# A change to a kernel

A Trainium2 kernel in raw Bass. Each change is traced through the code before it is run; then its result is given, and at the end why.

## The inputs

From the reference program:

~~~python
kernel_name = 'mk_seq_preln_d4_jaxref_r8_d91d40'
~~~

The reference program's inputs, by name, type and shape:

~~~text
L0_attn_x: float32 [4, 512, 128]
L0_attn_w_qkv: float32 [384, 128]
L0_attn_w_o: float32 [128, 128]
L0_ffn_q_node_w: float32 [15, 128]
L0_ffn_q_node_b: float32 [15]
L0_ffn_q_w1: float32 [16, 128, 64]
L0_ffn_q_b1: float32 [16, 64]
L0_ffn_q_w2: float32 [16, 64, 128]
L0_ffn_q_b2: float32 [16, 128]
L0_ffn_k_node_w: float32 [15, 128]
L0_ffn_k_node_b: float32 [15]
L0_ffn_k_w1: float32 [16, 128, 64]
L0_ffn_k_b1: float32 [16, 64]
L0_ffn_k_w2: float32 [16, 64, 128]
L0_ffn_k_b2: float32 [16, 128]
L0_ffn_v_node_w: float32 [15, 128]
L0_ffn_v_node_b: float32 [15]
L0_ffn_v_w1: float32 [16, 128, 64]
L0_ffn_v_b1: float32 [16, 64]
L0_ffn_v_w2: float32 [16, 64, 128]
L0_ffn_v_b2: float32 [16, 128]
L1_attn_Wq: float32 [128, 128]
L1_attn_Wk: float32 [128, 128]
L1_attn_Wv: float32 [128, 128]
L1_attn_Wout: float32 [128, 128]
L1_attn_bout: float32 [128]
L1_ffn_router_w: float32 [128, 16]
L1_ffn_router_b: float32 [16]
L1_ffn_w_gate: float32 [16, 128, 176]
L1_ffn_w_up: float32 [16, 128, 176]
L1_ffn_w_down: float32 [16, 176, 128]
L1_ffn_sw_gate: float32 [128, 176]
L1_ffn_sw_up: float32 [128, 176]
L1_ffn_sw_down: float32 [176, 128]
L2_attn_in_proj_w: float32 [256, 128]
L2_attn_conv_w: float32 [128, 1, 4]
L2_attn_conv_b: float32 [128]
L2_attn_x_proj_w: float32 [33, 128]
L2_attn_dt_proj_w: float32 [128, 1]
L2_attn_dt_proj_b: float32 [128]
L2_attn_A_log: float32 [128, 16]
L2_attn_out_proj_w: float32 [128, 128]
L2_ffn_Wg: float32 [128, 8]
L2_ffn_W1: float32 [8, 128, 256]
L2_ffn_W2: float32 [8, 128, 256]
L2_ffn_W3: float32 [8, 256, 128]
L3_attn_W_in: float32 [128, 128]
L3_attn_b_in: float32 [128]
L3_attn_W_gx: float32 [128, 128]
L3_attn_b_gx: float32 [128]
L3_attn_W_ga: float32 [128, 128]
L3_attn_b_ga: float32 [128]
L3_attn_a_param: float32 [128]
L3_attn_W_out: float32 [128, 128]
L3_attn_b_out: float32 [128]
L3_ffn_weight: float32 [8, 128, 128]
L3_ffn_bias: float32 [8, 128]
L3_ffn_router_weight: float32 [8, 128]
L3_ffn_router_bias: float32 [8]
~~~

## The kernel

This version passes the check below. Parts that the changes do not touch are left out, as marked.

~~~python
from contextlib import ExitStack
import numpy as np
import concourse.bass as bass
from concourse import mybir
F32 = mybir.dt.float32
BF16 = mybir.dt.bfloat16
U32 = mybir.dt.uint32
ALU = mybir.AluOpType
ACT = mybir.ActivationFunctionType
AX = mybir.AxisListType
P = 128
D = 128
NB, S = 4, 512
TT = S // P
NT = NB * TT
NTOK = NB * S
EPS = 1e-5
DEPTH, LEAF_W = 4, 64
LEAVES, NODES = 2 ** DEPTH, 2 ** DEPTH - 1
HCH = LEAVES * LEAF_W // P
OFF_PATH = 2.0 ** 60
SCALE0 = float(np.float32(1.0) / np.sqrt(D).astype(np.float32))
HEADS, DH = 16, 8
SCALE1 = float(DH ** (-0.25))
GROUPS = HEADS // 4
PARTS = 3
MROW = PARTS * PARTS * DH
KSTACK = 96
E1, F1, K1 = 16, 176, 2
F1R = F1 - P
CAP = int(np.ceil(1.25 * NTOK * K1 / E1))
NPAIR = E1 // 2
PT = 2 * CAP // P
SKIP = float(1 << 20)
NSTATE, DCONV = 16, 4
E2, H2 = 8, 256
E3 = 8
TREES = ("q", "k", "v")
# ... lines 39 to 67 left out
    before = np.triu(np.ones((P, P), np.float32), 1)
# ... lines 69 to 74 left out
def build(nc, a, out, upto=99):
    with ExitStack() as ctx:
        held = {}
        ctx.enter_context(nc.allow_non_contiguous_dma(reason="a bias goes one element to a partition"))
        def sb(name, shape, dt=F32):
            return ctx.enter_context(nc.sbuf_tensor("sb_" + name, shape, dt))
        def sem(name):
            if name not in held:
                held[name] = ctx.enter_context(nc.semaphore(name))
            return held[name]
        psum = ctx.enter_context(nc.psum_tensor("psum", [P, 8, S], F32))
# ... lines 86 to 88 left out
        sumrow, before, iota = sb("sumrow", [P, 4]), sb("before", [P, P], BF16), sb("iota", [P, 16])
# ... lines 90 to 99 left out
        WIDE = sb("wide", [P, 6 * LEAVES * LEAF_W])
# ... lines 101 to 122 left out
        dt_w, dt_b = sb("dt_w", [P, 1]), sb("dt_b", [P, 1])
        a_neg = sb("a_neg", [P, NSTATE])
        dt_rep = sb("dt_rep", [P, P])
        wg2 = sb("wg2", [P, E2])
        W_IN, W_GX, W_GA, W_OUT = range(4)
# ... lines 128 to 142 left out
        SCR = 15360
        scr = sb("scr", [P, SCR])
        def view(at, n, dt=F32):
            return scr[:, at:at + n] if dt is F32 else scr[:, at:at + n].bitcast(dt)
# ... lines 147 to 151 left out
        lt = view(10756, S)
        part_r, part_b = view(12288, S)[0:2 * NSTATE], view(12800, S // 2, BF16)[0:2 * NSTATE]
        hidden = view(0, HCH * S).rearrange("p (c s) -> p c s", c=HCH)
        qT0, kT0, v0 = view(4096, S), view(4608, S), view(5120, S)
# ... lines 156 to 175 left out
        def by_expert(at):
            return view(at, NT * E1).rearrange("p (t e) -> p t e", t=NT)
        def by_choice(n, dt=F32):
            return view(5632 + n * K1 * NT, K1 * NT, dt).rearrange("p (k t) -> p k t", k=K1)
# ... lines 180 to 196 left out
        def batches(at):
            return view(at, NB * S).rearrange("p (b s) -> p b s", b=NB)
        def ring(at, n):
            return view(at, n * S).rearrange("p (r s) -> p r s", r=n)
# ... lines 201 to 203 left out
        RB, RC = 4, 4
# ... lines 205 to 209 left out
        q_bounce = nc.dram_tensor("q_bounce", [HEADS, PARTS, DH, S], BF16, kind="Internal").ap()
        k_bounce = nc.dram_tensor("k_bounce", [HEADS, PARTS, DH, S], BF16, kind="Internal").ap()
        expert_in = nc.dram_tensor("expert_in", [E1 * CAP, D], F32, kind="Internal").ap()
        expert_out = nc.dram_tensor("expert_out", [E1 * CAP, D], F32, kind="Internal").ap()
        x_ready, ln_done = sem("x_ready"), sem("ln_done")
        GTILES = 4 * TT
        STACKS, BOUNCES = 16 * PARTS * (1 + PARTS), 16 * 2 * PARTS
        stacked, max_stacked = ([sem(f"{n}{g}") for g in range(GROUPS)] for n in ("stacked", "max_stacked"))
        PAIR_LOADS = 16 * 5
# ... lines 219 to 221 left out
        def x_before(stage):
            return NB * (stage + 1)
        def outs_before(stage):
            return NB * (FFN0, FFN1, ATTN2, ATTN3).index(stage)
        setup = sem("setup")
        SETUP = ("eye_b", "hid1", "logits1", "chosen1", "places1", "dt_rep", "a_neg", "xpad", "logits2", "apar", "apar_8", "apar_16", "logits3", "wparts")
        def turn(k, b):
            return b + NB * (k - 1)
        def run_tiles(engine, steps):
            per = 2 * PT
            def turn_of(u, begin):
                for c in range(per):
                    for k, step in enumerate(steps):
                        if step is None:
                            continue
                        if c >= k:
                            step(u, c - k, per * u + c - k, begin)
                        elif not begin:
                            step(u - 1, per + c - k, per * (u - 1) + per + c - k, False)
            turn_of(0, True)
# ... lines 242 to 265 left out
            def column(name):
                return a[name].rearrange("(n o) -> n o", o=1)
            def load(group, dst, src):
                sp.dma_start(dst, src).then_inc(sem(group), 16)
# ... lines 270 to 309 left out
            def bounce(b):
                sp.wait_ge(sem("kparts_ready"), b + 1)
                for i in range(PARTS):
                    sp.dma_start(q_bounce[:, i], qparts[:, i, :]).then_inc(sem("bounced"), 16)
                    sp.dma_start(k_bounce[:, i], kparts[:, i, :]).then_inc(sem("bounced"), 16)
                sp.wait_ge(sem("bounced"), (b + 1) * BOUNCES)
            def stack(b, g):
                hs = slice(4 * g, 4 * g + 4)
                for j in range(PARTS):
                    rows_j = slice(PARTS * DH * j, PARTS * DH * (j + 1))
                    sp.dma_start(qstack[rows_j, hs, :], q_bounce[hs].rearrange("h i d s -> (i d) h s")).then_inc(stacked[g], 16)
                    for i in range(PARTS):
                        r = DH * (PARTS * j + i)
                        sp.dma_start(kstack[r:r + DH, hs, :], k_bounce[hs, j].rearrange("h d s -> d h s")).then_inc(stacked[g], 16)
            def stack_maxima(b, g):
                n = GROUPS * b + g
                sp.wait_ge(sem("max_rows_ready"), n + 1)
                for i in range(PARTS):
                    sp.dma_start(qstack[96 + i:97 + i, 4 * g:4 * g + 4, :],
                                 max_rows[4 * i:4 * i + 4, g % 2, :]).then_inc(max_stacked[g], 16)
            def stack_batch(b, first, last):
                for g in range(GROUPS):
                    n = GROUPS * b + g
                    if g == 0 or not last:
                        if g >= 1 or not first:
                            sp.wait_ge(sem("scoresT1"), n * GTILES)
                        stack(b, 3) if g == 0 else stack(b + 1, g - 1)
                    if g < GROUPS - 1 or not last:
                        stack_maxima(*((b, g + 1) if g < GROUPS - 1 else (b + 1, 0)))
                    if g == 0 and not last:
                        bounce(b + 1)
# ... lines 341 to 358 left out
            def load_experts(q):
                es, r = slice(2 * q, 2 * q + 2), q % 2
                for at, n in ((0, "gate"), (F1, "up")):
                    sp.dma_start(gate_up[:, r, :, at:at + F1], a[f"L1_ffn_w_{n}"][es].rearrange("e d f -> d e f")).then_inc(x_loaded[r], 16)
                for k, (lo, hi) in enumerate(((0, P), (P, F1))):
                    sp.dma_start(down_[0:hi - lo, r, :, k, :],
                                 a["L1_ffn_w_down"][es].rearrange("e f d -> f e d")[lo:hi]).then_inc(x_loaded[r], 16)
# ... lines 366 to 380 left out
        def _(pool):
# ... lines 382 to 407 left out
            with pool.Fori(0, NB) as b:
                for n in range(NSTATE):
                    if n == 0:
                        pool.wait_ge(sem("dtx_taken"), b + 1)
                    pool.wait_ge(sem("b_spread"), b * NSTATE + n + 1)
                    if n >= RB:
                        pool.wait_ge(sem("scanned"), b * NSTATE + n - RB + 1)
                    nc.gpsimd.tensor_tensor(drive[:, n % RB, :], dtx_now[:], bcast_b[:, n % RB, :], ALU.mult).then_inc(sem("drive_ready"), 1)
        @block.tensor
        def _(pe):
            def bank(n, m=S):
                return psum[:, n, 0:m]
            def mm(out_, w, r, start=True, stop=True, **kw):
                return nc.tensor.matmul(out_, w, r, start=start, stop=stop, **kw)
            def layer_norm(s):
                n = NB * s
                def subtract_mean(b):
                    pe.wait_ge(x_ready, n + b + 1)
                    if b >= 2:
                        pe.wait_ge(sem("ln_squared"), n + b - 1)
                    mm(bank(b % 2), center[:], x[:, b, :]).then_inc(sem("ln_centered"), 1)
                def variance(b):
                    pe.wait_ge(sem("ln_squared"), n + b + 1)
                    if b >= 2:
                        pe.wait_ge(sem("ln_std"), n + b - 1)
                    for t in range(TT):
                        m = mm(psum[:, 2 + b % 2, t:t + 1], squares[:, b % 2, t * P:(t + 1) * P], mean[:, 0:1],
                               skip_group_check=True)
                    m.then_inc(sem("ln_var"), 1)
                def spread_rstd(b):
                    pe.wait_ge(sem("ln_diag"), n + b + 1)
                    if b >= 2:
                        pe.wait_ge(ln_done, n + b - 1)
                    mm(bank(4 + b % 2), ones[:], diag[:, b % 2, :]).then_inc(sem("ln_spread"), 1)
# ... lines 442 to 452 left out
            def stage_norm(s):
                layer_norm(s)
                pe.wait_ge(ln_done, NB * s + NB)
# ... lines 456 to 515 left out
                        def attend(t):
                            pe.wait_ge(sem("probs0"), b * TT + t + 1)
                            if t >= 2:
                                pe.wait_ge(sem("probsT0"), b * TT + t - 1)
                            for k in range(TT):
                                m = nc.tensor.transpose(psum[:, (2, 6)[t % 2], k * P:(k + 1) * P], probs0[:, t % 2, k * P:(k + 1) * P], eye[:])
                            m.then_inc(sem("probs_turned0"), 1)
# ... lines 523 to 530 left out
            def project_q(b):
                mm(bank(6), wT[:, WQ1, :], h[:, b, :]).then_inc(sem("qkv1_done"), 1)
            def project_k(b):
                pe.wait_ge(sem("qparts_ready"), b + 1)
                mm(bank(6), wT[:, WK1, :], h[:, b, :]).then_inc(sem("qkv1_done"), 1)
            def project_v(b):
                pe.wait_ge(sem("kparts_ready"), b + 1)
                mm(bank(6), wT[:, WV1, :], h[:, b, :]).then_inc(sem("qkv1_done"), 1)
            def turn_v(b):
                pe.wait_ge(sem("vT_ready"), b + 1)
                for t in range(TT):
                    m = nc.tensor.transpose(psum[:, 6, t * P:(t + 1) * P], vT1[:, t * P:(t + 1) * P], eye[:])
                m.then_inc(sem("v_turned"), 1)
            def score_for_max(b, g, i, first):
                j, t = divmod(i, TT)
                n = GROUPS * b + g
                if i == 0:
                    pe.wait_ge(stacked[g], (b + 1) * STACKS)
                if i >= 2 or not first:
                    pe.wait_ge(sem("maxed"), n * GTILES + i - 1)
                mm(bank(i % 2), qstack[0:96, 4 * g + j, t * P:(t + 1) * P], kstack[0:96, 4 * g + j, :]).then_inc(sem("scores1"), 1)
            def turn_maxima(b, g):
                n = GROUPS * b + g
                pe.wait_ge(sem("maxparts_ready"), n + 1)
                for t in range(TT):
                    m = mm(psum[0:4 * PARTS, 6, t * P:(t + 1) * P], maxparts[:, g % 2, t].rearrange("p i j -> p (i j)"), eye_b[:],
                           skip_group_check=True)
                m.then_inc(sem("max_turned"), 1)
            def score(b, g, i, first):
                kt, j = divmod(i, 4)
                n = GROUPS * b + g
                if i == 0:
                    pe.wait_ge(max_stacked[g], (b + 1) * 16 * PARTS)
                if i >= 2 or not first:
                    pe.wait_ge(sem("exp1"), n * GTILES + i - 1)
                mm(bank(2 + i % 2), kstack[:, 4 * g + j, kt * P:(kt + 1) * P], qstack[:, 4 * g + j, :]).then_inc(sem("scoresT1"), 1)
            def values(b, g, kt, first):
                n = GROUPS * b + g
                pe.wait_ge(sem("exp1"), n * GTILES + 4 * kt + 4)
                if kt == 0:
                    pe.wait_ge(sem("v_ready"), n + 1)
                    if not first:
                        pe.wait_ge(sem("head_raw_ready"), n)
                for j in range(4):
                    m = mm(psum[32 * j:32 * j + 32, 4, :], v32[:, kt, 4 * g + j, :], expT[:, kt % 2, j, :],
                           kt == 0, kt == TT - 1, tile_position=(0, 32 * j))
                m.then_inc(sem("keys_added"), 1)
            def sum_by_token(b, g):
                n = GROUPS * b + g
                pe.wait_ge(sem("head_raw_ready"), n + 1)
                if not (isinstance(b, int) and n == 0):
                    pe.wait_ge(sem("head_out_ready"), n)
                for t in range(TT):
                    m = mm(psum[:, 5, 4 * t:4 * t + 4], head_raw[:, t * P:(t + 1) * P], sumrow[:], skip_group_check=True)
                m.then_inc(sem("sums_by_token"), 1)
            def spread_inverse(b, g):
                n = GROUPS * b + g
                pe.wait_ge(sem("inv_rows_ready"), n + 1)
                for t in range(TT):
                    m = mm(psum[:, 5, t * P:(t + 1) * P], inv_rows[:, t].rearrange("p j c -> p (j c)"), eye[:], skip_group_check=True)
                m.then_inc(sem("inverse_spread"), 1)
            def project(b, g):
                n = GROUPS * b + g
                pe.wait_ge(sem("head_out_ready"), n + 1)
                if g == 0:
                    pe.wait_ge(x_ready, b + x_before(ATTN1))
                mm(bank(7), woT[:, g, :], head_out, g == 0, g == GROUPS - 1).then_inc(sem("attn_out1"), 1)
            def attend_batch(b, first, last):
                for g in range(GROUPS):
# ... lines 600 to 602 left out
                    for kt in range(TT):
                        for j in range(4):
# ... lines 605 to 608 left out
                            if j == 1 and kt >= 1:
                                values(b, g, kt - 1, begin)
                            elif j == 1 and not begin:
                                values(*prev, TT - 1, False)
                        if kt == 0 and (g < GROUPS - 1 or not last):
# ... lines 614 to 659 left out
            def turn_logits(k, b, n):
                pe.wait_ge(sem("route_logits"), turn(k, b) + 1)
                for t in range(TT):
                    m = nc.tensor.transpose(psum[:, 1, t * P:(t + 1) * P], lt[:, t * P:(t + 1) * P], eye[:])
                m.then_inc(sem("route_logits_turned"), 1)
            def turn_weights(k, b, n):
                pe.wait_ge(sem("route_weights"), turn(k, b) + 1)
                for t in range(TT):
                    m = nc.tensor.transpose(psum[0:n, 3, t * P:(t + 1) * P], weight[:, t, 0:n], eye[:])
                m.then_inc(sem("route_weights_turned"), 1)
# ... lines 670 to 702 left out
                    m = mm(psum[:, 0, (t + 1) * E1:NT * E1].rearrange("p (t e) -> p t e", t=later), ones_b[:],
                           chosen1[:, t, :].unsqueeze(1).broadcast_to([P, later, E1]), False, t == NT - 2, skip_group_check=True)
                m.then_inc(sem("counted1"), 1)
                for b in range(1, NB):
                    shared(b)
                def tile(c):
                    p, j = divmod(c, PT)
                    if j == PT // 2:
                        return ((slice(0, P // 2), p, 0), (slice(P // 2, P), p, 1))
                    return ((slice(0, P), p, j // (PT // 2 + 1)),)
                def turn_in(u, c, n, begin):
                    r = c // PT
                    if c % PT == 0:
                        pe.wait_ge(x_loaded[r], PAIR_LOADS * (u + 1))
                    if c >= 2 or not begin:
                        pe.wait_ge(sem("xT1_ready"), n - 1)
                    nc.tensor.transpose(psum[:, c % 2, 0:P], x_in[:, r, c % PT, :], eye[:]).then_inc(sem("x1_turned"), 1)
                def gate_and_up(u, c, n, begin):
                    pe.wait_ge(sem("xT1_ready"), n + 1)
                    if c >= 2 or not begin:
                        pe.wait_ge(sem("hid1_ready"), n - 1)
                    for rows_, p, e in tile(c):
                        m = mm(psum[rows_, 2 + c % 2, 0:2 * F1], xT_in[:, c % 2, rows_], gate_up[:, p, e, :],
                               tile_position=(0, rows_.start))
                    m.then_inc(sem("up1_done"), 1)
                def turn_hidden(u, c, n, begin):
                    pe.wait_ge(sem("hid1_ready"), n + 1)
                    if c >= 2 or not begin:
                        pe.wait_ge(sem("hidT1_ready"), n - 1)
                    for k in range(2):
                        m = nc.tensor.transpose(psum[:, 4 + c % 2, k * P:(k + 1) * P], hid_rows[:, c % 2, k * P:(k + 1) * P], eye[:])
                    m.then_inc(sem("hid1_turned"), 1)
                def down(u, c, n, begin):
                    pe.wait_ge(sem("hidT1_ready"), n + 1)
                    if c >= 2 or not begin:
                        pe.wait_ge(sem("y1_ready"), n - 1)
                    for rows_, p, e in tile(c):
                        for k in range(2):
                            m = mm(psum[rows_, 6 + c % 2, 0:D], hidT[:, c % 2, k, rows_], down_[:, p, e, k, :], k == 0, k == 1,
                                   tile_position=(0, rows_.start))
                    m.then_inc(sem("y1_done"), 1)
                pe.wait_ge(sem("shared_added"), NB)
                run_tiles(pe, (turn_in, gate_and_up, turn_hidden, down))
                for b in range(NB):
                    pe.wait_ge(sem("combined"), b + 1)
                    if b >= 2:
                        pe.wait_ge(x_ready, x_before(FFN1) + b - 1)
                    for t in range(TT):
                        m = nc.tensor.transpose(psum[:, 6 + b % 2, t * P:(t + 1) * P], gathered[:, b * TT + t, 0, :], eye[:])
                    m.then_inc(sem("batch_out"), 1)
            if upto >= ATTN2:
                stage_norm(ATTN2)
                pe.wait_ge(sem("ffn1_loaded"), 16 * N_FFN1)
                pe.wait_ge(setup, SETUP.index("xpad") + 1)
                def convolve(b):
                    pe.wait_ge(sem("xin_ready"), b + 1)
                    if b >= 2:
                        pe.wait_ge(sem("xconv_ready"), b - 1)
                    for k in range(DCONV):
                        m = mm(bank(4 + b % 2), conv_diag[:, k, :], xpad[:, b, k:k + S], k == 0, k == DCONV - 1)
                    m.then_inc(sem("conv_ready"), 1)
                def state_inputs(b):
                    pe.wait_ge(sem("xconv_ready"), b + 1)
                    if b >= 1:
                        pe.wait_ge(sem("bc_parts"), b)
                    mm(bank(6), wT[:, WSSM, :], xconv[:, b, :])
                    mm(bank(7), dt_rep[:], xconv[:, b, :]).then_inc(sem("ssm_done"), 1)
                for b in range(NB):
                    if b >= 2:
                        pe.wait_ge(sem("xin_ready"), b - 1)
                        pe.wait_ge(sem("zgate_ready"), b - 1)
                    mm(bank(b % 2), wT[:, WX2, :], h[:, b, :])
                    mm(bank(2 + b % 2), wT[:, WZ2, :], h[:, b, :]).then_inc(sem("proj2_done"), 1)
                    if b >= 1:
                        convolve(b - 1)
                    if b >= 2:
                        state_inputs(b - 2)
                convolve(NB - 1)
                state_inputs(NB - 2)
                state_inputs(NB - 1)
                pe.wait_ge(sem("dtx_ready"), NB)
                def add_state(b, n):
                    pe.wait_ge(sem("read_ready"), b * NSTATE + n + 1)
                    mm(bank(6), eye[:], read[:, n % 2, :], n == 0, n == NSTATE - 1).then_inc(sem("y_added"), 1)
                def project_out(b):
                    pe.wait_ge(sem("ygate_ready"), b + 1)
                    mm(bank(7), wT[:, WOUT2, :], ygate[:]).then_inc(sem("batch_out"), 1)
                def states(b, begin):
                    for n in range(NSTATE):
                        if n >= 2 or not begin:
                            pe.wait_ge(sem("b_spread"), b * NSTATE + n - 1)
                        mm(bank(n % 2), pick[:, n, :], wparts[:, b, :]).then_inc(sem("b_done"), 1)
                        if n >= RC or not begin:
                            pe.wait_ge(sem("read_ready"), b * NSTATE + n - RC + 1)
                        mm(bank(2 + n % RC), pick[:, NSTATE + n, :], wparts[:, b, :]).then_inc(sem("c_done"), 1)
                        if n == 1 and not begin:
                            project_out(b - 1)
                        if n >= 2:
                            add_state(b, n - 2)
                    add_state(b, NSTATE - 2)
                    add_state(b, NSTATE - 1)
                states(0, True)
                with pe.Fori(1, NB) as b:
                    states(b, False)
                project_out(NB - 1)
            if upto >= FFN2:
                stage_norm(FFN2)
                pe.wait_ge(sem("ffn2_loaded"), 64)
                with pe.Fori(0, NB) as b:
                    pe.wait_ge(x_ready, b + x_before(FFN2))
                    mm(psum[0:E2, 0, :], wg2[:], h[:, b, :]).then_inc(sem("route_scored"), 1)
                    turn_logits(1, b, E2)
                    turn_weights(1, b, E2)
                    pe.wait_ge(sem("route_parts"), turn(1, b) + 1)
                    NC = 2 * E2
                    def down2(i):
                        e, k = divmod(i, 2)
                        pe.wait_ge(sem("hid2_ready"), b * NC + i + 1)
                        m = mm(bank(7), w3_2[:, e, k, :], hid0[:, i % 2, :], i == 0, i == NC - 1)
                        m.then_inc(sem("down2_done"), 1)
                    for i in range(NC):
                        e, k = divmod(i, 2)
                        s0 = 2 * (i % 2)
                        if i >= 2:
                            pe.wait_ge(sem("gact2_ready"), b * NC + i - 1)
                            pe.wait_ge(sem("prod2_ready"), b * NC + i - 1)
                        mm(bank(s0), w1_2[:, e, k * P:(k + 1) * P], h[:, b, :])
                        mm(bank(s0 + 1), w2_2[:, e, k * P:(k + 1) * P], h[:, b, :]).then_inc(sem("up2_done"), 1)
                        if k == 0:
                            if e >= 2:
                                pe.wait_ge(sem("hid2_ready"), b * NC + 2 * (e - 1))
                            mm(bank(4 + e % 2), pick[:, e, :], wparts[:, b, :]).then_inc(sem("weights_spread"), 1)
                        if i >= 1:
                            down2(i - 1)
                    down2(NC - 1)
            if upto >= ATTN3:
                stage_norm(ATTN3)
                pe.wait_ge(sem("attn3_loaded"), 16 * 9)
                with pe.Fori(0, NB) as b:
                    pe.wait_ge(x_ready, b + x_before(ATTN3))
                    mm(bank(0), w_3[:, W_IN, :], h[:, b, :]).then_inc(sem("proj3_done"), 1)
                    pe.wait_ge(sem("xw_ready"), b + 1)
                    mm(bank(1), w_3[:, W_GX, :], xw)
                    mm(bank(2), w_3[:, W_GA, :], xw).then_inc(sem("proj3_done"), 1)
                    pe.wait_ge(sem("state3_ready"), b + 1)
                    mm(bank(7), w_3[:, W_OUT, :], st3).then_inc(sem("batch_out"), 1)
            if upto >= FFN3:
                stage_norm(FFN3)
                pe.wait_ge(sem("ffn3_loaded"), 48)
                with pe.Fori(0, NB) as b:
                    pe.wait_ge(x_ready, b + x_before(FFN3))
                    mm(psum[0:E3, 0, :], wT[:, WROUT3, 0:E3], h[:, b, :]).then_inc(sem("route_scored"), 1)
                    turn_logits(2, b, E3)
                    turn_weights(2, b, E3)
                    pe.wait_ge(sem("route_parts"), turn(2, b) + 1)
                    mm(bank(7), bias3[0:E3, :], sel3[0:E3, :], True, False)
                    for e in range(E3):
                        r = e % 2
                        if e >= 2:
                            pe.wait_ge(sem("picked_ready"), b * E3 + e - 1)
                        mm(bank(4 + r), pick[:, e, :], wparts[:, b, :]).then_inc(sem("weights_spread"), 1)
                        if e >= 1:
                            pe.wait_ge(sem("picked_ready"), b * E3 + e)
                            mm(bank(7), w_e3[:, e - 1, :], picked[:, (e - 1) % 2, :], False, False).then_inc(sem("y3_added"), 1)
                    pe.wait_ge(sem("picked_ready"), b * E3 + E3)
                    mm(bank(7), w_e3[:, E3 - 1, :], picked[:, (E3 - 1) % 2, :], False, True).then_inc(sem("y3_added"), 1)
            pe.wait_ge(x_ready, x_before(min(upto, 7) + 1))
            for b in range(NB):
                for t in range(TT):
                    m = nc.tensor.transpose(psum[:, b, t * D:(t + 1) * D], x[:, b, t * P:(t + 1) * P], eye[:])
                m.then_inc(sem("x_turned"), 1)
        @block.scalar
        def _(act):
            def bank(n, m=S):
                return psum[:, n, 0:m]
            def f(out_, in_, func, **kw):
                return nc.scalar.activation(out_, in_, func, **kw)
            def layer_norm(s):
                n = NB * s
                for b in range(NB + 1):
                    if b < NB:
                        act.wait_ge(sem("ln_centered"), n + b + 1)
                        if b >= 2:
                            act.wait_ge(sem("ln_var"), n + b - 1)
                        f(centered[:, b, :], bank(b % 2), ACT.Copy)
                        f(squares[:, b % 2, :], bank(b % 2), ACT.Square).then_inc(sem("ln_squared"), 1)
                    if b >= 1:
                        act.wait_ge(sem("ln_var"), n + b)
                        f(ln_std_t[:, b - 1, :], psum[:, 2 + (b - 1) % 2, 0:TT], ACT.Sqrt, bias=eps[:]).then_inc(sem("ln_std"), 1)
            act.wait_ge(sem("cleared"), 5)
            for k in range(3):
                act.wait_ge(sem("w_turned"), k + 1)
                f(wT[:, 4 * k:4 * k + 4, :], bank(4 + k).rearrange("p (n d) -> p n d", n=4), ACT.Copy).then_inc(sem("wT_ready"), 1)
            layer_norm(ATTN0)
            act.wait_ge(sem("attn0_mm"), 1)
            f(value_sum[:], psum[:, 0, 0:NB], ACT.Copy).then_inc(sem("attn0_out"), 1)
            act.wait_ge(sem("attn0_mm"), 2)
            f(attn0[:], psum[:, 1, 0:NB], ACT.Copy).then_inc(sem("attn0_out"), 1)
            if upto >= FFN0:
                layer_norm(FFN0)
# ... lines 903 to 916 left out
                    def copy_turned(t):
                        act.wait_ge(sem("probs_turned0"), b * TT + t + 1)
                        f(probsT0[:, :, t * P:(t + 1) * P], bank((2, 6)[t % 2]).rearrange("p (k q) -> p k q", k=TT),
                          ACT.Copy).then_inc(sem("probsT0"), 1)
# ... lines 921 to 929 left out
            def copy_vT(b):
                act.wait_ge(sem("qkv1_done"), 3 * b + 3)
                f(vT1, bank(6), ACT.Copy).then_inc(sem("vT_ready"), 1)
            def copy_max_rows(b, g):
                n = GROUPS * b + g
                act.wait_ge(sem("max_turned"), n + 1)
                if not (isinstance(b, int) and n < 2):
                    act.wait_ge(max_stacked[(g + 2) % GROUPS], (b + g // 2) * 16 * PARTS)
                f(max_rows[0:4 * PARTS, g % 2, :], psum[0:4 * PARTS, 6, :], ACT.Copy).then_inc(sem("max_rows_ready"), 1)
            def copy_heads(b, g):
                n = GROUPS * b + g
                act.wait_ge(sem("keys_added"), (n + 1) * TT)
                if not (isinstance(b, int) and n == 0):
                    act.wait_ge(sem("head_out_ready"), n)
                f(head_raw, bank(4), ACT.Copy).then_inc(sem("head_raw_ready"), 1)
# ... lines 945 to 984 left out
                def copy_in(u, c, n, begin):
                    act.wait_ge(sem("x1_turned"), n + 1)
                    if c >= 2 or not begin:
                        act.wait_ge(sem("up1_done"), n - 1)
                    f(xT_in[:, c % 2, :], psum[:, c % 2, 0:P], ACT.Copy).then_inc(sem("xT1_ready"), 1)
                def gate(u, c, n, begin):
                    act.wait_ge(sem("up1_done"), n + 1)
                    if c >= 2 or not begin:
                        act.wait_ge(sem("hid1_ready"), n - 1)
                    f(gate_act[:, c % 2, :], psum[:, 2 + c % 2, 0:F1], ACT.Silu).then_inc(sem("gate1_ready"), 1)
                def copy_out(u, c, n, begin):
                    r = c // PT
                    act.wait_ge(sem("y1_done"), n + 1)
                    if c % PT == 0 and not begin:
                        act.wait_ge(y_stored[r], 16 * u)
                    f(y_rows[:, r, c % PT, :], psum[:, 6 + c % 2, 0:D], ACT.Copy).then_inc(sem("y1_ready"), 1)
                run_tiles(act, (copy_in, gate, None, copy_out))
            if upto >= ATTN2:
# ... lines 1003 to 1006 left out
                def conv_silu(b):
                    act.wait_ge(sem("conv_ready"), b + 1)
                    f(xconv[:, b, :], bank(4 + b % 2), ACT.Silu, bias=conv_b[:]).then_inc(sem("xconv_ready"), 1)
# ... lines 1010 to 1026 left out
                def states(b, begin):
                    if not begin:
                        act.wait_ge(sem("drive_ready"), b * NSTATE)
                    f(dtx_now[:], dtx[:, b, :], ACT.Copy).then_inc(sem("dtx_taken"), 1)
                    for n in range(NSTATE):
                        r = n % RB
                        act.wait_ge(sem("b_done"), b * NSTATE + n + 1)
                        if n >= RB or not begin:
                            act.wait_ge(sem("drive_ready"), b * NSTATE + n - RB + 1)
                            act.wait_ge(sem("scanned"), b * NSTATE + n - RB + 1)
                        f(bcast_b[:, r, :], bank(n % 2), ACT.Copy).then_inc(sem("b_spread"), 1)
                        f(decay[:, r, :], dt[:, b, :], ACT.Exp, scale=a_neg[:, n:n + 1]).then_inc(sem("decay_ready"), 1)
# ... lines 1039 to 1041 left out
            if upto >= FFN2:
                layer_norm(FFN2)
                act.wait_ge(setup, SETUP.index("logits2") + 1)
                NC = 2 * E2
# ... lines 1046 to 1085 left out
        def _(dve):
            v = nc.vector
            def bank(n, m=S):
                return psum[:, n, 0:m]
            class Steps:
                def __init__(self, name, b, per, before=0):
                    self.sem, self.b, self.per, self.n, self.before = sem(name), b, per, 0, before
                def did(self, instruction):
                    instruction.then_inc(self.sem, 1)
                    self.n += 1
                def wait(self):
                    dve.wait_ge(self.sem, self.b * self.per + (self.before + self.n))
                def then(self, instruction_of):
                    self.wait()
                    self.did(instruction_of())
                def end(self):
                    assert self.n == self.per, self.n
# ... lines 1103 to 1118 left out
            def add_to_x(b, n):
                v.tensor_tensor(x[:, b, :], bank(n), x[:, b, :], ALU.add).then_inc(x_ready, 1)
# ... lines 1121 to 1155 left out
            def cut(b, tag, src, scale, parts, rem):
                st = Steps(tag + "_step", b, PARTS)
                st.did(v.tensor_scalar(parts(0), src, scale, None, ALU.mult))
                st.then(lambda: v.scalar_tensor_tensor(rem, src, scale, parts(0), ALU.mult, ALU.subtract))
                st.then(lambda: v.tensor_copy(parts(1), rem))
                st.wait()
                st.end()
                v.tensor_tensor(parts(2), rem, parts(1), ALU.subtract).then_inc(sem(tag + "parts_ready"), 1)
            def cut_q(b):
                dve.wait_ge(sem("qkv1_done"), 3 * b + 1)
                if not (isinstance(b, int) and b == 0):
                    dve.wait_ge(sem("bounced"), b * BOUNCES)
                cut(b, "q", bank(6), SCALE1, lambda i: qparts[:, i, :], qrem)
            def cut_k(b):
                dve.wait_ge(sem("qkv1_done"), 3 * b + 2)
                if not (isinstance(b, int) and b == 0):
                    dve.wait_ge(sem("bounced"), b * BOUNCES)
                    dve.wait_ge(stacked[GROUPS - 1], b * STACKS)
                cut(b, "k", bank(6), SCALE1, lambda i: kparts[:, i, :], krem)
            def values_by_token(b):
                dve.wait_ge(sem("v_turned"), b + 1)
                v.tensor_copy(vtok, bank(6).rearrange("p (t h d) -> p t h d", t=TT, h=HEADS)).then_inc(sem("vtok_ready"), 1)
            def place_values(b, g):
                hs = slice(4 * g, 4 * g + 4)
                dve.wait_ge(sem("vtok_ready"), b + 1)
                if not (isinstance(b, int) and b == 0):
                    dve.wait_ge(sem("keys_added"), (GROUPS * (b - 1) + g + 1) * TT)
                v.tensor_copy(v32[:, :, hs, 0:DH], vtok[:, :, hs, :]).then_inc(sem("v_ready"), 1)
            def maximum(b, g, i):
                j, t = divmod(i, TT)
                dve.wait_ge(sem("scores1"), (GROUPS * b + g) * GTILES + i + 1)
                v.reduce_max(headmax[:, g % 2, t, j:j + 1], bank(i % 2), AX.X).then_inc(sem("maxed"), 1)
            def cut_maxima(b, g):
                n = GROUPS * b + g
                dve.wait_ge(sem("maxed"), (n + 1) * GTILES)
                if not (isinstance(b, int) and n < 2):
                    dve.wait_ge(sem("max_turned"), n - 1)
                cut(n, "max", headmax[:, g % 2], -1.0, lambda i: maxparts[:, g % 2, :, i, :], maxrem[:, g % 2])
            def invert_sums(b, g):
                n = GROUPS * b + g
                dve.wait_ge(sem("sums_by_token"), n + 1)
                v.reciprocal(sum_inv, psum[:, 5, 0:4 * TT].rearrange("p (t j) -> p t j", t=TT)).then_inc(sem("sum_inv_ready"), 1)
                dve.wait_ge(sem("sum_inv_ready"), n + 1)
                v.tensor_copy(inv_rows, sum_inv.unsqueeze(3).broadcast_to([P, TT, 4, 32])).then_inc(sem("inv_rows_ready"), 1)
            def divide_heads(b, g):
                n = GROUPS * b + g
                dve.wait_ge(sem("inverse_spread"), n + 1)
                if not (isinstance(b, int) and n == 0):
                    dve.wait_ge(sem("attn_out1"), n)
                v.tensor_tensor(head_out, head_raw, bank(5), ALU.mult).then_inc(sem("head_out_ready"), 1)
            def add_attention(b):
                dve.wait_ge(sem("attn_out1"), GROUPS * b + GROUPS)
                v.scalar_tensor_tensor(x[:, b, :], bank(7), bout1[:], x[:, b, :], ALU.add, ALU.add).then_inc(x_ready, 1)
# ... lines 1209 to 1261 left out
            def weight_parts(k, b, src, n):
                st = Steps("k_step", turn(k, b), 4, NB * (PARTS + 4))
                st.did(v.tensor_copy(wparts[0:n, b, :], src))
                st.then(lambda: v.tensor_tensor(part_r[0:n, :], src, wparts[0:n, b, :], ALU.subtract))
                st.then(lambda: v.tensor_copy(part_b[0:n, :], part_r[0:n, :]))
                st.then(lambda: v.tensor_copy(wparts[32:32 + n, b, :], part_b[0:n, :]))
                st.end()
                v.tensor_tensor(wparts[64:64 + n, b, :], part_r[0:n, :], part_b[0:n, :], ALU.subtract).then_inc(sem("route_parts"), 1)
            def two_best(st, n, of):
                st.did(v.memset(top_f[:, :, 0:4], 0.0))
                for t in range(TT):
                    st.did(v.max(top[:, t, :], of(t)))
                st.wait()
                st.did(v.memset(top_f[:, :, 4:8], 0.0))
                for t in range(TT):
                    st.did(v.max_index(top_at[:, t, :], top[:, t, :], of(t)))
                st.then(lambda: v.tensor_copy(top_f[:, :, 0:2], top_at[:, :, 0:2]))
                st.wait()
            def clear_logits(stage, k):
                dve.wait_ge(ln_done, NB * stage + NB)
                v.memset(lt, 0.0).then_inc(setup, 1)
            def best(n, t, k):
                return iota[:, 0:n], top_f[:, t, k:k + 1]
# ... lines 1285 to 1292 left out
                def each(per_tile):
                    return per_tile.unsqueeze(2).broadcast_to([P, NT, E1])
# ... lines 1295 to 1322 left out
                def shared_products(b):
                    for n, (src, gates_, dst, rr) in enumerate(((5, shared_act0, shared_hid0, slice(0, P)),
                                                                (6, shared_act1, shared_hid1, slice(0, F1R)))):
                        dve.wait_ge(sem("shared_gate"), 2 * b + n + 1)
                        dve.wait_ge(sem("shared_up"), 2 * b + 2)
                        if b >= 1:
                            dve.wait_ge(sem("shared_out"), b)
                        m = v.tensor_tensor(dst[rr], psum[rr, src, :], gates_[rr], ALU.mult)
                    m.then_inc(sem("shared_hid"), 1)
                def add_shared(b):
                    dve.wait_ge(sem("shared_out"), b + 1)
                    v.tensor_tensor(x[:, b, :], bank(7), x[:, b, :], ALU.add).then_inc(sem("shared_added"), 1)
# ... lines 1335 to 1341 left out
                st.then(lambda: v.tensor_scalar(beyond, place, float(CAP), None, ALU.is_ge))
                st.did(v.scalar_tensor_tensor(gather_f, place, float(CAP - 1), base, ALU.min, ALU.add))
                st.did(v.scalar_tensor_tensor(pair_weight, place, float(CAP), pair_weight, ALU.is_lt, ALU.mult))
                st.did(v.tensor_tensor(scatter_f, place, base, ALU.add))
                st.then(lambda: v.scalar_tensor_tensor(scatter_f, beyond, SKIP, scatter_f, ALU.mult, ALU.add))
                st.then(lambda: v.tensor_copy(gather_at, gather_f))
                st.end()
                v.tensor_copy(scatter_at, scatter_f).then_inc(setup, 1)
                for b in range(1, NB):
                    add_shared(b - 1)
                    shared_products(b)
                add_shared(NB - 1)
                def hidden_rows(u, c, n, begin):
                    dve.wait_ge(sem("gate1_ready"), n + 1)
                    if c >= 2 or not begin:
                        dve.wait_ge(sem("hid1_turned"), n - 1)
                    v.tensor_tensor(hid_rows[:, c % 2, 0:F1], psum[:, 2 + c % 2, F1:2 * F1], gate_act[:, c % 2, :],
                                    ALU.mult).then_inc(sem("hid1_ready"), 1)
                def copy_hidden(u, c, n, begin):
                    dve.wait_ge(sem("hid1_turned"), n + 1)
                    if c >= 2 or not begin:
                        dve.wait_ge(sem("y1_done"), n - 1)
                    v.tensor_copy(hidT[:, c % 2], psum[:, 4 + c % 2, 0:2 * P].rearrange("p (f t) -> p f t", f=2)).then_inc(sem("hidT1_ready"), 1)
                run_tiles(dve, (None, hidden_rows, copy_hidden, None))
                def combine(b):
                    dve.wait_ge(gathered_sem[b], 16 * K1 * TT)
                    for t in range(b * TT, (b + 1) * TT):
                        m = v.tensor_scalar(gathered[:, t, 0, :], gathered[:, t, 0, :], pair_weight[:, 0, t:t + 1], None, ALU.mult)
                    m.then_inc(sem("max_step"), 1)
                    dve.wait_ge(sem("max_step"), NB * GROUPS * PARTS + b + 1)
                    for t in range(b * TT, (b + 1) * TT):
                        m = v.scalar_tensor_tensor(gathered[:, t, 0, :], gathered[:, t, 1, :], pair_weight[:, 1, t:t + 1],
                                                   gathered[:, t, 0, :], ALU.mult, ALU.add)
                    m.then_inc(sem("combined"), 1)
                def add_routed(b):
                    dve.wait_ge(sem("batch_out"), b + outs_before(FFN1) + 1)
                    add_to_x(b, 6 + b % 2)
                for b in range(NB):
                    combine(b)
                    if b >= 1:
                        add_routed(b - 1)
                add_routed(NB - 1)
            if upto >= ATTN2:
                layer_norm(ATTN2)
                dve.wait_ge(sem("wT_ready"), 3)
                v.tensor_scalar(dt_rep[:], ones[:], wT[:, WSSM, 2 * NSTATE:2 * NSTATE + 1], None, ALU.mult).then_inc(setup, 1)
                dve.wait_ge(sem("act_setup"), 2)
                v.tensor_scalar(a_neg[:], a_neg[:], -1.0, None, ALU.mult).then_inc(setup, 1)
                for k in range(DCONV):
                    v.tensor_scalar(conv_diag[:, k, :], eye[:], conv_w[:, k:k + 1], None, ALU.mult)
                v.memset(xpad[:, :, 0:DCONV - 1], 0.0).then_inc(setup, 1)
                for b in range(NB):
                    dve.wait_ge(sem("ssm_done"), b + 1)
                    v.tensor_scalar(dtv[:, b, :], bank(7), dt_w[:], dt_b[:], ALU.mult, ALU.add).then_inc(sem("dtv_ready"), 1)
                    bcp = psum[0:2 * NSTATE, 6, :]
                    st = Steps("k_step", b, 4, NB * PARTS)
                    st.did(v.tensor_copy(wparts[0:32, b, :], bcp))
                    st.then(lambda: v.tensor_tensor(part_r, bcp, wparts[0:32, b, :], ALU.subtract))
                    st.then(lambda: v.tensor_copy(part_b, part_r))
                    st.then(lambda: v.tensor_copy(wparts[32:64, b, :], part_b))
                    st.end()
                    v.tensor_tensor(wparts[64:96, b, :], part_r, part_b, ALU.subtract).then_inc(sem("bc_parts"), 1)
                for b in range(NB):
                    dve.wait_ge(sem("dtl_step"), 2 * NB + b + 1)
                    dve.wait_ge(sem("dtv_ready"), b + 1)
                    v.scalar_tensor_tensor(dt[:, b, :], dtv[:, b, :], 0.0, dtl[:, b, :], ALU.max, ALU.add).then_inc(sem("dt_ready"), 1)
                for b in range(NB):
                    dve.wait_ge(sem("dt_ready"), b + 1)
                    v.tensor_tensor(dtx[:, b, :], dt[:, b, :], xconv[:, b, :], ALU.mult).then_inc(sem("dtx_ready"), 1)
                def scan(b, n, begin):
                    i = b * NSTATE + n
                    dve.wait_ge(sem("decay_ready"), i + 1)
                    dve.wait_ge(sem("drive_ready"), i + 1)
                    if n >= RB or not begin:
                        dve.wait_ge(sem("read_ready"), i - RB + 1)
                    v.tensor_tensor_scan(state[:, n % RB, :], decay[:, n % RB, :], drive[:, n % RB, :], 0.0,
                                         ALU.mult, ALU.add).then_inc(sem("scanned"), 1)
                def read_state(b, n, begin):
                    i = b * NSTATE + n
                    dve.wait_ge(sem("c_done"), i + 1)
                    if n >= 2 or not begin:
                        dve.wait_ge(sem("y_added"), i - 1)
                    dve.wait_ge(sem("scanned"), i + 1)
                    v.tensor_tensor(read[:, n % 2, :], bank(2 + n % RC), state[:, n % RB, :], ALU.mult).then_inc(sem("read_ready"), 1)
                def gate_batch(b, begin):
                    dve.wait_ge(sem("y_added"), b * NSTATE + NSTATE)
                    dve.wait_ge(sem("zgate_ready"), NB)
                    v.tensor_tensor(ygate[:], bank(6), zgate[:, b, :], ALU.mult).then_inc(sem("ygate_ready"), 1)
                def add_batch(b):
                    dve.wait_ge(sem("batch_out"), b + outs_before(ATTN2) + 1)
                    add_to_x(b, 7)
                def states(b, begin):
                    for n in range(NSTATE + 1):
                        if n < NSTATE:
                            scan(b, n, begin)
                        if n == 1 and not begin:
                            gate_batch(b - 1, False)
                        if n >= 1:
                            read_state(b, n - 1, begin)
                        if n == 4 and not begin:
                            add_batch(b - 1)
                states(0, True)
                with dve.Fori(1, NB) as b:
                    states(b, False)
                gate_batch(NB - 1, False)
                add_batch(NB - 1)
            if upto >= FFN2:
                layer_norm(FFN2)
                clear_logits(FFN2, 2)
                NC = 2 * E2
                with dve.Fori(0, NB) as b:
                    dve.wait_ge(sem("route_logits_turned"), turn(1, b) + 1)
                    st = Steps("q_step", b, R2_STEPS, Q_STEPS + R1_STEPS)
                    two_best(st, E2, lambda t: psum[:, 1, t * P:t * P + E2])
                    v.tensor_tensor(small[:, 0, :], top[:, :, 1], top[:, :, 0], ALU.subtract).then_inc(sem("route_shift"), 1)
                    dve.wait_ge(sem("route_exp"), turn(1, b) + 1)
                    st.did(v.tensor_scalar(small[:, 2, :], small[:, 1, :], 1.0, None, ALU.add))
                    st.then(lambda: v.reciprocal(small[:, 3, :], small[:, 2, :]))
                    st.then(lambda: v.tensor_tensor(small[:, 4, :], small[:, 1, :], small[:, 3, :], ALU.mult))
                    st.wait()
                    for t in range(TT):
                        for k, dst in ((0, weight), (1, prob)):
                            i, at = best(E2, t, k)
                            st.did(v.tensor_scalar(dst[:, t, 0:E2], i, at, small[:, 3 + k, t:t + 1], ALU.is_equal, ALU.mult))
                    st.wait()
                    for t in range(TT):
                        m = v.tensor_tensor(weight[:, t, 0:E2], weight[:, t, 0:E2], prob[:, t, 0:E2], ALU.add)
                        if t < TT - 1:
                            st.did(m)
                    st.end()
                    m.then_inc(sem("route_weights"), 1)
                    dve.wait_ge(sem("route_weights_turned"), turn(1, b) + 1)
                    weight_parts(1, b, psum[0:E2, 3, :], E2)
                    for i in range(NC):
                        e, k = divmod(i, 2)
                        s0, r = 2 * (i % 2), i % 2
                        dve.wait_ge(sem("gact2_ready"), b * NC + i + 1)
                        v.tensor_tensor(prod0[:, r, :], bank(s0 + 1), gact0[:, r, :], ALU.mult).then_inc(sem("prod2_ready"), 1)
                        dve.wait_ge(sem("weights_spread"), b * E2 + e + 1)
                        if i >= 2:
                            dve.wait_ge(sem("down2_done"), b * NC + i - 1)
                        dve.wait_ge(sem("prod2_ready"), b * NC + i + 1)
                        v.tensor_tensor(hid0[:, r, :], bank(4 + e % 2), prod0[:, r, :], ALU.mult).then_inc(sem("hid2_ready"), 1)
                    dve.wait_ge(sem("down2_done"), b * NC + NC)
                    add_to_x(b, 7)
            if upto >= ATTN3:
                layer_norm(ATTN3)
                dve.wait_ge(sem("act_setup"), 5)
                v.scalar_tensor_tensor(a_par[:, 1:2], a_par[:, 0:1], 0.0, a_par[:, 1:2], ALU.max, ALU.add).then_inc(setup, 1)
                dve.wait_ge(setup, SETUP.index("apar") + 1)
                v.tensor_scalar(a_par[:, 2:3], a_par[:, 1:2], -8.0, None, ALU.mult).then_inc(setup, 1)
                v.tensor_scalar(a_par[:, 3:4], a_par[:, 1:2], -16.0, None, ALU.mult).then_inc(setup, 1)
                with dve.Fori(0, NB) as b:
                    dve.wait_ge(sem("gx_ready"), b + 1)
                    st = Steps("max_step", b, 2, NB * GROUPS * PARTS + NB)
                    st.did(v.tensor_tensor(gx, gx, xw, ALU.mult))
                    dve.wait_ge(sem("drv_ready"), b + 1)
                    st.then(lambda: v.tensor_tensor(gx, gx, drv, ALU.mult))
                    st.wait()
                    st.end()
                    v.tensor_tensor_scan(st3, dec, gx, 0.0, ALU.mult, ALU.add).then_inc(sem("state3_ready"), 1)
                    dve.wait_ge(sem("batch_out"), b + outs_before(ATTN3) + 1)
                    v.scalar_tensor_tensor(x[:, b, :], bank(7), b_3[:, W_OUT:W_OUT + 1], x[:, b, :], ALU.add, ALU.add).then_inc(x_ready, 1)
            if upto >= FFN3:
                layer_norm(FFN3)
                clear_logits(FFN3, 3)
                v.memset(wparts[:], 0.0).then_inc(setup, 1)
                dve.wait_ge(setup, SETUP.index("wparts") + 1)
                with dve.Fori(0, NB) as b:
                    dve.wait_ge(sem("route_logits_turned"), turn(2, b) + 1)
                    st = Steps("q_step", b, 15, Q_STEPS + R1_STEPS + NB * R2_STEPS)
                    two_best(st, E3, lambda t: psum[:, 1, t * P:t * P + E3])
                    for t in range(TT):
                        i, at = best(E3, t, 0)
                        st.did(v.tensor_scalar(chosen[:, t, 0:E3], i, at, None, ALU.is_equal))
                    st.wait()
                    st.end()
                    for t in range(TT):
                        i, at = best(E3, t, 1)
                        m = v.scalar_tensor_tensor(weight[:, t, 0:E3], i, at, chosen[:, t, 0:E3], ALU.is_equal, ALU.add)
                    m.then_inc(sem("route_weights"), 1)
                    dve.wait_ge(sem("route_weights_turned"), turn(2, b) + 1)
                    v.tensor_copy(sel3[0:E3, :], psum[0:E3, 3, :])
                    v.tensor_copy(wparts[0:E3, b, :], psum[0:E3, 3, :]).then_inc(sem("route_parts"), 1)
                    for e in range(E3):
                        r = e % 2
                        dve.wait_ge(sem("weights_spread"), NB * E2 + b * E3 + e + 1)
                        if e >= 2:
                            dve.wait_ge(sem("y3_added"), b * E3 + e - 1)
                        v.tensor_tensor(picked[:, r, :], h[:, b, :], bank(4 + r), ALU.mult).then_inc(sem("picked_ready"), 1)
                    dve.wait_ge(sem("y3_added"), b * E3 + E3)
                    add_to_x(b, 7)
N_CLEARED = 19
N_FFN1 = 3 + 2 + 2 + 2
def kernel(**inputs):
    import concourse.bacc as bacc
    from concourse.bass_utils import run_bass_kernel_spmd
    nc = bacc.Bacc("TRN2", target_bir_lowering=False, num_devices=1)
    arrays = {name: np.ascontiguousarray(value) for name, value in {**inputs, **shape_constants()}.items()}
    args = {name: nc.dram_tensor(name, value.shape, mybir.dt.from_np(value.dtype), kind="ExternalInput").ap()
            for name, value in arrays.items()}
    out = nc.dram_tensor("out", (NTOK, D), F32, kind="ExternalOutput").ap()
    build(nc, args, out)
    result = run_bass_kernel_spmd(nc, [arrays], core_ids=[0])
    return result.results[0]["out"].reshape(NB, S, D)
~~~

## The check

Each version is built for the chip and then run in the instruction-level simulator with its race detector on. The run must end, and the outputs must be finite and agree with the reference within bounds. A version can fail by a data race, a semaphore race, a deadlock, NaN or inf, wrong values, a read of memory that it has not written, or a refusal by the build. The simulator fills memory that was never written with NaN and refuses most reads of bytes that still belong to an earlier tile.

## Change 1, to the kernel above

~~~diff
--- before.py
+++ after.py
@@ -795,15 +795,17 @@
                         if n >= RC or not begin:
                             pe.wait_ge(sem("read_ready"), b * NSTATE + n - RC + 1)
                         mm(bank(2 + n % RC), pick[:, NSTATE + n, :], wparts[:, b, :]).then_inc(sem("c_done"), 1)
-                        if n == 1 and not begin:
+                        if n == RC and not begin:
                             project_out(b - 1)
-                        if n >= 2:
-                            add_state(b, n - 2)
-                    add_state(b, NSTATE - 2)
-                    add_state(b, NSTATE - 1)
+                        if n >= RC:
+                            add_state(b, n - RC)
+                        elif not begin:
+                            add_state(b - 1, NSTATE + n - RC)
                 states(0, True)
                 with pe.Fori(1, NB) as b:
                     states(b, False)
+                for n in range(NSTATE - RC, NSTATE):
+                    add_state(NB - 1, n)
                 project_out(NB - 1)
             if upto >= FFN2:
                 stage_norm(FFN2)
@@ -1434,11 +1436,11 @@
                     for n in range(NSTATE + 1):
                         if n < NSTATE:
                             scan(b, n, begin)
-                        if n == 1 and not begin:
+                        if n == RC - 1 and not begin:
                             gate_batch(b - 1, False)
                         if n >= 1:
                             read_state(b, n - 1, begin)
-                        if n == 4 and not begin:
+                        if n == 2 * RC and not begin:
                             add_batch(b - 1)
                 states(0, True)
                 with dve.Fori(1, NB) as b:
~~~

### Trace

1. Hunks in order.
 - PE `states`: `project_out(b - 1)` moves from n == 1 to n == RC (4). `add_state` lags by 4 instead of 2. The first four trips of a later batch finish the previous batch's states 12 to 15, and the two trailing calls go. Touched: bank 6, bank 7, `read`, `ygate`, `read_ready`, `y_added`, `batch_out`.
 - PE after the Fori: `add_state(NB - 1, n)` for n = 12..15, then `project_out(NB - 1)`.
 - DVE `states`: `gate_batch(b - 1)` moves from n == 1 to n == 3, and `add_batch(b - 1)` from n == 4 to n == 8. Touched: banks 6 and 7, `ygate`, `x`, `ygate_ready`, `x_ready`.

2. Count of `y_added`. Batch 0 adds states 0..11 (12 increments). In the loop with b = 1, n = 0..3 adds batch 0's states 12..15 (13..16), and n = 4..15 adds batch 1's 0..11 (17..28). b = 3 ends at 60, and the tail brings 64. The order of i = 16b+n is unbroken, so a value v still means that states 0..v-1 are added. The final gate waits for 3*16+16 = 64, which is reached.

3. Does the two-slot `read` ring deadlock with a lag of four? DVE `read_state` i waits `y_added >= i - 1`. PE trip i waits `read_ready >= i - 3` before the C matmul, then adds i-4.
 - Trip 4: needs read_ready 1. Read 0 has no `y_added` wait and c_done 1 exists. The add gives y_added 1.
 - Trip 5: needs read_ready 2. Read 1 has no such wait either. y_added becomes 2.
 - Trip 6: needs read 2, which needs y_added 1, present.
 - Trip i: read i-4 needs y_added i-5, while i-4 are already there.
 One increment is to spare, so the ring only holds DVE closer to PE.

4. The ACT and Pool side of that chain. Trip i also waits `b_spread >= i - 1`, that is ACT spread i-2, which needs b_done i-1 (issued), and drive_ready and scanned at i-5. The DVE scan i-6 behind that precedes read i-4. Read i-4 follows scan i-3 on DVE. Scan i-3 needs decay i-2 and drive i-2, so spread i-3, which needs scanned i-6, and Pool's drive i-3, which needs scanned no higher. Its own wait is read_ready i-6. Every index in the chain stays below PE's trip i. No cycle in mid batch.

5. Batch boundary, b = 1. DVE ends batch 0 with read 15, which needs y_added 14.
 - PE n = 0: b_spread 15, read_ready 13; read 12 needs y_added 11, and 12 exist. The add gives 13.
 - n = 1: b_spread 16, read_ready 14; read 13 needs 12. The add gives 14.
 - n = 2: b_spread 17. ACT first waits drive_ready 16, which Pool gives after b_spread 16 and scanned 12. ACT then needs scanned 13. read_ready 15: read 14 needs 13. The add gives 15.
 - n = 3: b_spread 18 (scanned 14). read_ready 16: read 15 needs y_added 14, present. The add gives 16.
 PE reaches 16 without needing any read of batch 1.

6. DVE over the same stretch: scan 16; scan 17, read 16 (y_added 15, PE n = 2); scan 18, read 17 (y_added 16, PE n = 3); scan 19, then the gate. Scan 19 needs decay 20: spread 19 needs b_done 20, which PE issues first in n = 3, and scanned 16. It also waits read_ready 16. `gate_batch(0)` waits y_added 16, present. PE n = 4 waits b_spread 19, read_ready 17 (read 16 is before the gate), then ygate_ready 1. The gate needs nothing from PE n = 4, so this closes.

7. Is bank 6 overwritten before the gate reads it? At n = 4 the order on PE is `project_out(b - 1)`, with `pe.wait_ge(sem("ygate_ready"), b + 1)` called with b-1, and only then `add_state(b, 0)` with start True. The gate's completion is therefore awaited before the first write of the new sum. The gate itself waits for the sixteenth add, so it reads the finished sum.

8. Accumulation flags. start is n == 0 and stop is n == 15, now with the loop's edge inside a group. The Trainium skill's PSUM page says that a `first_mm` clears only the bank it writes in its quadrants. The matmuls in between go to banks 0..5, so bank 6's bits survive. In traced order too, start, middle and stop follow one another, from the prologue into the body and from the body into the tail.

9. Could `read` be overwritten while the lagging add still needs it? Read 16 writes slot 0, last holding state 14, after y_added 15; read 17 writes slot 1 after y_added 16, which covers state 15. In general y_added i-1 covers state i-2, the slot's previous tenant. Each add also waits `read_ready` at its own index plus one: (b-1)*16 + 13 at n = 0, the right number.

10. Banks 2..5: the C matmul i reuses the bank of i-4 after read_ready i-3, so the reader has finished. The `state` ring is guarded by the same count in `scan`. Neither wait changed.

11. `ygate` has one buffer. The gate for batch b waits y_added 16(b+1), reached by an add that PE runs after `project_out(b - 1)` of n = 4. The page on TensorE says that matmuls complete in program order, so the older read of `ygate` is over.

12. Bank 7: `project_out(b)` must follow the DVE read by `add_batch(b - 1)`. That add is issued at n = 8, the gate for b at n = 3 of the next batch or after the loop, and `ygate_ready` comes from the gate. Between them lie DVE waits on its own later work: `read_state` waits `scanned`. The skill gives the VectorE queue as strict FIFO. The add's read is behind that signal.

13. Does `add_batch` at n = 8 block anything? It waits batch_out of `project_out(b - 1)`, issued at PE n = 4, which needs only gate, spread 3 and read 0 of the batch. `x_ready` still rises once per batch, in order.

14. Tail: adds 60..63 wait read_ready 61..64. Read 60 needs y_added 59, with 60 present; read 62 needs 61, which add 60 gives; read 63 needs 62, which add 61 gives. Then gate, `project_out(3)` and `add_batch(3)` follow. The next norm's bank 0 write comes after `project_out(3)` on PE, hence after the C and B readers.

15. No operand changes shape, engine or memory. ACT's loop lines around `states` are left out. Riskiest is the new batch's first add into bank 6; the `ygate_ready` wait in `project_out` just before it closes that. Forecast: the version should pass.

Verdict before the run: it passes the check (chance of passing: 94 in 100).

### Result

The version passed the check.

## Why change 1 passed

A near version deadlocked:

~~~text
DeadlockException: Deadlock detected!
simulate(): machine quiescent with 13 timeline(s) still parked — deadlock:
  Core 0: PE waits for DVE, DVE waits for PE.
  The program has branches, so an instruction said to be still to come may never run.
  Core 0: PE is stuck at I-3488 (Matmult, kernel.py:421): ygate_ready (Sem214) is 0 and must be >= 1. DVE I-7510 (TensorTensor, kernel.py:1431) would add 1, but comes 8 instructions after I-7494, where DVE is stuck; 1 more instruction would add to it.
[cut]
~~~

From that version to this one:

~~~diff
--- before.py
+++ after.py
@@ -1437,5 +1437,5 @@
                         if n < NSTATE:
                             scan(b, n, begin)
-                        if n == RC and not begin:
+                        if n == RC - 1 and not begin:
                             gate_batch(b - 1, False)
                         if n >= 1:
~~~

The tightest spot is the hand-over between batches. At n == RC (4), PE runs `project_out(b - 1)`, which waits for `ygate_ready`, before `add_state(b, 0)`. Nothing on DVE ahead of the gate may therefore need that add.

Take b = 1. `read_state` for i = 18 waits `y_added >= i - 1`, that is 17, and the seventeenth increment comes from `add_state(1, 0)`, behind `project_out(0)`. With `if n == RC - 1 and not begin`, DVE issues scan 19, then the gate, then read 18. Before the gate it has issued only reads 16 and 17, which need `y_added` 15 and 16. PE gives both at its n = 2 and n = 3, and 16 is also what the gate waits for.

The near version put the gate at `n == RC`, after read 18. The message has PE stuck with `ygate_ready` at 0, DVE stuck at I-7494, and the gate, I-7510, 8 instructions further on. It does not print DVE's wait; it is likely read 18's `y_added >= 17`. The rule comes from the code's waits: the gate must precede the first read that needs the new batch's first add.

The trace in hindsight. The forecast was right. Step 6 decided it, with steps 5 and 7: its order "scan 19, then the gate" and "The gate needs nothing from PE n = 4" are what the near version breaks. It did not name read 18, next after the gate, as the instruction that must stay behind it.

Step 13 is false in "spread 3": PE's n = 4 waits `b_spread` 19 for b = 1, whose last increment comes from the batch's spread 2 (i = 18). Its conclusion stands.

The pass settles the simulator's view of the lag across the loop edge and of the open accumulation in bank 6. A chip run is not run. Steps 4 to 6 also use ACT's calls of `states`, which are in left-out lines; they take them to be a first batch with `begin` true and later ones with it false, as on PE and DVE.

To carry over. When a lagged consumer's adds are moved across a batch edge behind a wait for the other engine's gate, list that engine's instructions ahead of the gate and check that none waits for an add issued behind it.
